# A change to a kernel

A Trainium2 kernel in Tile for eight cores. Each change is traced through the code before it is run; then its result is given, and at the end why.

## The inputs

From the reference program:

~~~python
kernel_name = 'mk_flamingo_gated_d1_seqx_r4_2a2c68'
~~~

The reference program's inputs, by name, type and shape, before any split over the cores:

~~~text
x: bfloat16 [4, 1024, 256]
ctx_1024: bfloat16 [4, 77, 256]
g_xattn: bfloat16 [1]
g_ffn: bfloat16 [1]
L0_xattn_W_q: bfloat16 [256, 256]
L0_xattn_b_q: bfloat16 [256]
L0_xattn_W_k: bfloat16 [256, 256]
L0_xattn_b_k: bfloat16 [256]
L0_xattn_W_v: bfloat16 [256, 256]
L0_xattn_b_v: bfloat16 [256]
L0_xattn_W_o: bfloat16 [256, 256]
L0_xattn_b_o: bfloat16 [256]
L0_ffn_ln_g: bfloat16 [256]
L0_ffn_ln_b: bfloat16 [256]
L0_ffn_Wr: bfloat16 [256, 7]
L0_ffn_W1: bfloat16 [7, 256, 1024]
L0_ffn_W3: bfloat16 [7, 256, 1024]
L0_ffn_W2: bfloat16 [7, 1024, 256]
L0_ffn_W1s: bfloat16 [256, 1024]
L0_ffn_W3s: bfloat16 [256, 1024]
L0_ffn_W2s: bfloat16 [1024, 256]
~~~

## The kernel

This version passes the check below.

~~~python
from concourse import mybir
from concourse.replica_groups import get_cc_xor_peer_info
import concourse.bass as bass
F32 = mybir.dt.float32
F16 = mybir.dt.float16
BF = mybir.dt.bfloat16
FR = mybir.dt.float32r
U32 = mybir.dt.uint32
AF = mybir.ActivationFunctionType
ALU = mybir.AluOpType
AX = mybir.AxisListType
B, S, D, T = 4, 1024, 256, 77
TP = 78
H, E, FF = 16, 7, 1024
CAPACITY = 732
EARLY = 5
EPS = 1e-5
GROUP = [list(range(8))]
NF = 2 * B * E
ET = mybir.EngineType
MANUAL = {ET.PE, ET.DVE, ET.Activation}
def input_shard_spec():
    return {}
def kernel(tc, ins, outs):
    nc = tc.nc
    out = outs[0]
    V, A, P, PE, SP = nc.vector, nc.scalar, nc.gpsimd, nc.tensor, nc.sync
    pid = nc.partition_id()
    with tc.sbuf_pool(name="const", bufs=1) as cp, tc.sbuf_pool(name="wts", bufs=1) as wp, tc.psum_pool(
        name="ps", bufs=1
    ) as ps:
        def bank(tag, dt=F32):
            return ps.tile([128, 512 if dt == F32 else 1024], dt, tag=tag, name="ps" + tag, bufs=2)
        def xbank(dt=F32):
            return bank("X", dt)
        ap_ctx = tc.sbuf_pool(name="attn", bufs=1)
        ap = ap_ctx.__enter__()
        order = tc.manual_schedule(engines=MANUAL | {ET.SP, ET.Pool})
        order.__enter__()
        xt = cp.tile([128, B, D], BF, name="xt")
        xv = ins["x"][:].rearrange("b (p c) d -> p b c d", c=8)
        ctx_sb = ap.tile([T, B, D], BF, name="ctx_sb")
        w_sb = {}
        for n in ("W_k", "W_q", "W_v", "W_o"):
            w_sb[n] = ap.tile([128, 2, D], BF, name=n)
        def load_w(n, q=SP):
            q.dma_start(out=w_sb[n][:], in_=ins["L0_xattn_" + n][:].rearrange("(k p) i -> p k i", p=128))
        brow = ap.tile([1, 2, H, 32], BF, name="brow")
        V.memset(brow[:, :, :, 16:32], 0.0)
        V.memset(brow[:, 0, :, 16:17], -4.0)
        rows = ap.tile([1, 4, D], BF, name="rows")
        gs = ap.tile([1, 2], BF, name="gs")
        idb = cp.tile([128, 128], BF, name="idb")
        P.memset(idb[:], 0.0)
        P.affine_select(out=idb[:], in_=idb[:], pattern=[[-1, 128]], base=0, channel_multiplier=1,
                        compare_op=ALU.not_equal, fill=1.0)
        A.preload_act_table_set("exp_and_others")
        A.dma_start(out=ctx_sb[:], in_=ins["ctx_1024"][:].rearrange("b t d -> t b d"))
        load_w("W_k", A)
        for b in (0, 2):
            SP.dma_start(out=xt[:, b : b + 2].unsqueeze(2), in_=xv[:, b : b + 2, bass.ds(pid, 1), :])
        load_w("W_q")
        SP.dma_start(out=brow[:, 0, :, 0:16], in_=ins["L0_xattn_b_k"][:].rearrange("(o h d) -> o h d", o=1, d=16))
        SP.dma_start(out=brow[:, 1, :, 0:16], in_=ins["L0_xattn_b_q"][:].rearrange("(o h d) -> o h d", o=1, d=16))
        load_w("W_v")
        load_w("W_o")
        SP.dma_start(out=rows[:, 2, :], in_=ins["L0_ffn_ln_g"][:].unsqueeze(0))
        SP.dma_start(out=rows[:, 3, :], in_=ins["L0_ffn_ln_b"][:].unsqueeze(0))
        SP.dma_start(out=rows[:, 0, :], in_=ins["L0_xattn_b_v"][:].unsqueeze(0))
        SP.dma_start(out=gs[:, 0:1], in_=ins["g_xattn"][:].unsqueeze(0))
        SP.dma_start(out=gs[:, 1:2], in_=ins["g_ffn"][:].unsqueeze(0))
        SP.dma_start(out=rows[:, 1, :], in_=ins["L0_xattn_b_o"][:].unsqueeze(0))
        wr_sb = ap.tile([128, 2, E], BF, name="wr_sb")
        SP.dma_start(out=wr_sb[:], in_=ins["L0_ffn_Wr"].rearrange("(k p) e -> p k e", p=128))
        w1s = wp.tile([128, 2, FF], BF, name="w1s")
        w3s = wp.tile([128, 2, FF], BF, name="w3s")
        w2s = wp.tile([128, 8, D], BF, name="w2s")
        SP.dma_start(out=w1s[:], in_=ins["L0_ffn_W1s"].rearrange("(k p) f -> p k f", p=128))
        SP.dma_start(out=w3s[:], in_=ins["L0_ffn_W3s"].rearrange("(k p) f -> p k f", p=128))
        SP.dma_start(out=w2s[:], in_=ins["L0_ffn_W2s"].rearrange("(k p) d -> p k d", p=128))
        w1, w3, w2 = [], [], []
        def load_expert(e, pool):
            t = pool[:, e - EARLY] if e >= EARLY else pool.tile([128, 6, FF], BF, name=f"we_{e}")
            t1, t3, t2 = t[:, 0:2], t[:, 2:4], t[:, 4:6].rearrange("p k (c d) -> p (k c) d", d=D)
            SP.dma_start(out=t1, in_=ins["L0_ffn_W1"][e].rearrange("(k p) f -> p k f", p=128))
            SP.dma_start(out=t3, in_=ins["L0_ffn_W3"][e].rearrange("(k p) f -> p k f", p=128))
            SP.dma_start(out=t2, in_=ins["L0_ffn_W2"][e].rearrange("(k p) d -> p k d", p=128))
            w1.append(t1)
            w3.append(t3)
            w2.append(t2)
        for e in range(EARLY):
            load_expert(e, wp)
        hm = ap.tile([128, 4], F32, name="hm")
        P.memset(hm[:], 0.25)
        P.affine_select(out=hm[:], in_=hm[:], pattern=[[-32, 4]], base=0, channel_multiplier=1, compare_op=ALU.is_ge, fill=0.0)
        P.affine_select(out=hm[:], in_=hm[:], pattern=[[32, 4]], base=31, channel_multiplier=-1, compare_op=ALU.is_ge, fill=0.0)
        hmb = hm[:].unsqueeze(2).to_broadcast([128, 4, TP])
        mhalf = cp.tile([128, 2], F32, name="mhalf")
        P.memset(mhalf[:], -0.5)
        ones = cp.tile([128, 128], BF, name="ones")
        V.memset(ones[:], 1.0)
        wkT = ap.tile([128, 2, H, 32], BF, name="wkT")
        V.memset(wkT[:, :, :, 16:32], 0.0)
        wqT = ap.tile([128, 2, H, 32], FR, name="wqT")
        V.memset(wqT[:, :, :, 16:32].bitcast(F32), 0.0)
        ctxT = ap.tile([128, 2, B, TP], BF, name="ctxT")
        V.memset(ctxT[:, :, :, T:TP], 0.0)
        mps = [ap.tile([128, H, 32], F16, name=f"mp{i}") for i in range(2)]
        for m in mps:
            V.memset(m[:], 0.0)
        zrow = cp.tile([1, 512], BF, name="zrow")
        V.memset(zrow[:], 0.0)
        idf = cp.tile([128, 128], F32, name="idf")
        idh = cp.tile([128, 128], F16, name="idh")
        V.tensor_copy(idf[:], idb[:])
        V.tensor_copy(idh[:], idb[:])
        every = [cp.tile([128, 8, D], BF, name=f"every{b}") for b in range(B)]
        vh = ap.tile([T, B, H, 17], F16, name="vh")
        P.memset(vh[:, :, :, 16:17], 1.0)
        P.memset(every[0][:].bitcast(F32), 0.0)
        def transpose_w(n, p):
            for k in range(2):
                for o in range(2):
                    PE.transpose(p[:, k * 256 + o * 128 : k * 256 + o * 128 + 128],
                                 w_sb[n][:, o, k * 128 : k * 128 + 128], idb[:])
        def keep_warm(n, at=None):
            p = live[at] if at else bank("B")
            for _ in range(n):
                PE.matmul(p[:, 256:384], ones[:], ones[:], start=True, stop=True)
        live = {}
        keep_warm(17)
        cps = xbank(BF)
        cpv = cps[:, 0 : 2 * B * TP].rearrange("p (k b t) -> p k b t", k=2, b=B)
        for k in range(2):
            for b in range(B):
                PE.transpose(cpv[:, k, b, 0:T], ctx_sb[:, b, k * 128 : k * 128 + 128], idb[0:T, 0:T])
        for k in range(2):
            A.activation(ctxT[:, k, :, 0:T], cpv[:, k, :, 0:T], AF.Copy)
        p = xbank(BF)
        transpose_w("W_k", p)
        A.activation(wkT[:].rearrange("p k h d -> p (k h) d")[:, :, 0:16],
                     p[:, 0:512].rearrange("p (h d) -> p h d", d=16), AF.Copy)
        one = ones[0:1, 0:1]
        cv = cp.tile([128, 16], F32, name="cv")
        gz = cp.tile([128, 2], F32, name="gz")
        tg = cp.tile([128, 2], F32, name="tg")
        def biases():
            cvp = live["biases"] = bank("Y")
            for i in range(2):
                for c in range(4):
                    PE.matmul(cvp[:, 4 * i + c : 4 * i + c + 1], brow[:, i, 4 * c : 4 * c + 4, :].rearrange("o h d -> o (h d)"),
                              one, start=True, stop=True)
            A.activation(cv[:, 0:8], cvp[:, 0:8], AF.Copy)
        def queries_w():
            p = xbank(BF)
            keep_warm(5)
            transpose_w("W_q", p)
            A.activation(wqT[:].rearrange("p k h d -> p (k h) d")[:, :, 0:16],
                         p[:, 0:512].rearrange("p (h d) -> p h d", d=16), AF.Copy)
        KA = ap.tile([128, 4, B, TP], F32, name="KA")
        KAb = [ap.tile([128, 4, 4, TP], FR, name=f"KAb{b}", tag="KAb", bufs=3) for b in range(3)]
        kps = {}
        def key_mm(c):
            kp = kps[c] = bank("AB"[c % 2])
            for k in range(2):
                PE.matmul(kp[:, 0 : B * TP], wkT[:, k, 4 * c : 4 * c + 4, :].rearrange("p h d -> p (h d)"),
                          ctxT[:, k].rearrange("p b t -> p (b t)"), start=(k == 0), stop=(k == 1))
        def key_act(c):
            A.activation(KA[:, c].rearrange("p b t -> p (b t)"), kps[c][:, 0 : B * TP], AF.Identity, bias=cv[:, c : c + 1])
        def key_dve(c):
            V.scalar_tensor_tensor(KAb[0][:, c], kps[c][:, 0:TP].unsqueeze(1).to_broadcast([128, 4, TP]), cv[:, c : c + 1], hmb,
                                   op0=ALU.add, op1=ALU.mult)
        wvT = ap.tile([128, 2, D], BF, name="wvT")
        woT = ap.tile([128, 2, D], FR, name="woT")
        def values_w():
            p = xbank(BF)
            transpose_w("W_v", p)
            A.activation(wvT[:].rearrange("p k d -> p (k d)"), p[:, 0:512], AF.Copy)
        st = ap.tile([128, B, 6], F32, name="st")
        mv = ap.tile([128, B, 2], F32, name="mv")
        rstd = ap.tile([128, B], F32, name="rstd")
        xn = ap.tile([128, B, D], F32, name="xn")
        xnT = ap.tile([128, 2, 512], FR, name="xnT")
        QA = ap.tile([128, 4, 512], FR, name="QA")
        def stats(hf):
            for b in (2 * hf, 2 * hf + 1):
                V.bn_stats(st[:, b], xt[:, b])
        def spread(hf):
            for b in (2 * hf, 2 * hf + 1):
                V.bn_aggr(mv[:, b], st[:, b])
            bs = slice(2 * hf, 2 * hf + 2)
            V.tensor_scalar(rstd[:, bs], mv[:, bs, 1], EPS, None, op0=ALU.add)
            P.tensor_tensor(rstd[:, bs], rstd[:, bs], mhalf[:], op=ALU.pow)
        def normed(*bs):
            for b in bs:
                V.tensor_scalar(xn[:, b], xt[:, b], mv[:, b, 0:1], rstd[:, b : b + 1], op0=ALU.subtract, op1=ALU.mult)
        def normedT(hf):
            hs = slice(256 * hf, 256 * hf + 256)
            two = [xbank(), xbank()]
            for b in (2 * hf, 2 * hf + 1):
                for k in range(2):
                    PE.transpose(two[k][:, (b % 2) * 128 : (b % 2) * 128 + 128], xn[:, b, k * 128 : k * 128 + 128], idf[:])
            A.activation(xnT[:, 0, hs], two[0][:, 0:256], AF.Copy)
            V.tensor_copy(xnT[:, 1, hs], two[1][:, 0:256])
        def queries_mm(hf):
            hs = slice(256 * hf, 256 * hf + 256)
            for c2 in range(2):
                qp = live["q", hf, c2] = xbank()
                for c in (2 * c2, 2 * c2 + 1):
                    for k in range(2):
                        PE.matmul(qp[:, (c % 2) * 256 : (c % 2) * 256 + 256],
                                  wqT[:, k, 4 * c : 4 * c + 4, :].rearrange("p h d -> p (h d)"), xnT[:, k, hs],
                                  start=(k == 0), stop=(k == 1))
        def queries_out(hf):
            hs = slice(256 * hf, 256 * hf + 256)
            for c in range(4):
                src = live["q", hf, c // 2][:, (c % 2) * 256 : (c % 2) * 256 + 256]
                if hf and c < 2:
                    V.tensor_scalar(QA[:, c, hs], src, cv[:, 4 + c : 5 + c], None, op0=ALU.add)
                else:
                    A.activation(QA[:, c, hs], src, AF.Identity, bias=cv[:, 4 + c : 5 + c])
        def columns():
            p = live["columns"] = bank("Y")
            for i, r in enumerate((2, 3, 0)):
                for k in range(2):
                    PE.matmul(p[:, 2 * i + k : 2 * i + k + 1], rows[:, r, 128 * k : 128 * k + 128], one, start=True, stop=True)
            PE.matmul(p[:, 6:8], ones[0:1, :], gs[:], start=True, stop=True)
            A.activation(cv[:, 8:16], p[:, 0:8], AF.Copy)
            A.activation(gz[:], p[:, 0:2], AF.Copy, scale=(1.0 + EPS) ** -0.5)
            A.activation(tg[:], cv[:, 14:16], AF.Tanh)
        def values(b2):
            vp = xbank() if b2 else bank("Y")
            for b in (2 * b2, 2 * b2 + 1):
                for k in range(2):
                    PE.matmul(vp[0:T, (b % 2) * 256 : (b % 2) * 256 + 256], ctxT[:, k, b, 0:T], wvT[:, k],
                              start=(k == 0), stop=(k == 1))
            vv = vp[0:T, :].rearrange("p (b h d) -> p (b h) d", b=2, d=16)
            vhv = vh[:, 2 * b2 : 2 * b2 + 2].rearrange("p b h d -> p (b h) d")[:, :, 0:16]
            A.activation(vhv, vv, AF.Copy)
        bvB = ap.tile([128, 2, 128], FR, name="bvB")
        xb = wqT[:].rearrange("p k h d -> p (k h d)").bitcast(F32).rearrange("p (b d) -> p b d", b=B)
        bias_sb = ap.tile([128, D], F32, name="bias_sb")
        def prep_wo():
            p = xbank(BF)
            transpose_w("W_o", p)
            A.activation(woT[:].rearrange("p k d -> p (k d)"), p[:, 0:512], AF.Copy)
        def prep_o():
            p = live["bo"] = xbank()
            for k in range(2):
                PE.matmul(p[:, 0:D], bvB[:, k], woT[:, k], start=(k == 0), stop=False)
            PE.matmul(p[:, 0:D], ones[0:1, :], rows[:, 1, :], start=False, stop=True)
        def prep_x():
            A.activation(bias_sb[:], live["bo"][:, 0:D], AF.Copy, scale=tg[:, 0:1])
            for b in range(B):
                P.tensor_tensor(xb[:, b], xt[:, b], bias_sb[:], op=ALU.add)
        gwr = ap.tile([128, 2, 8], F32, name="gwr")
        g12 = ap.tile([128, 2, 16], FR, name="g12")
        bB = ap.tile([128, 2, 128], BF, name="bB")
        br8 = ap.tile([128, 8], F32, name="br8")
        iota = cp.tile([128, 128], BF, name="iota")
        slot1 = cp.tile([128, 1], F32, name="slot1")
        iota7 = cp.tile([128, E], F32, name="iota7")
        tri = cp.tile([128, 128], BF, name="tri")
        ramp = cp.tile([128, 16], BF, name="ramp")
        below = cp.tile([128, 8], BF, name="below")
        tb = cp.tile([128, 8, 128], BF, name="tb")
        def prep_pool():
            P.tensor_copy(bvB[:], cv[:, 12:14].unsqueeze(2).to_broadcast([128, 2, 128]))
            P.memset(gwr[:], 0.0)
            P.iota(iota7[:], pattern=[[1, E]], base=0, channel_multiplier=0, allow_small_or_imprecise_dtypes=True)
            for k in range(2):
                P.tensor_scalar(gwr[:, k, 0:E], wr_sb[:, k], gz[:, k : k + 1], None, op0=ALU.mult)
            P.tensor_copy(g12[:, :, 0:8], gwr[:])
            P.tensor_tensor(g12[:, :, 8:16], gwr[:], g12[:, :, 0:8].bitcast(F32), op=ALU.subtract)
            P.tensor_copy(bB[:], cv[:, 10:12].unsqueeze(2).to_broadcast([128, 2, 128]))
        def prep_router():
            p = xbank()
            for k in range(2):
                PE.matmul(p[:, 0:E], bB[:, k], wr_sb[:, k], start=(k == 0), stop=(k == 1))
            V.memset(br8[:, E:8], -1e30)
            V.tensor_copy(br8[:, 0:E], p[:, 0:E])
        def prep_positions():
            P.iota(slot1[:], pattern=[[0, 1]], base=1, channel_multiplier=1, allow_small_or_imprecise_dtypes=True)
            P.memset(tri[:], 1.0)
            P.affine_select(out=tri[:], in_=tri[:], pattern=[[1, 128]], base=0, channel_multiplier=-1,
                            compare_op=ALU.is_gt, fill=0.0)
            P.iota(iota[:], pattern=[[1, 128]], base=1, channel_multiplier=0, allow_small_or_imprecise_dtypes=True)
            P.memset(ramp[:, 0:8], 1.0)
            P.memset(ramp[:, 8:16], 0.0)
            P.tensor_copy(below[:], ramp[:, bass.ds(8 - pid, 8)])
        def prep_blocks(c0, c1):
            P.tensor_tensor(tb[:, c0:c1], idb[:].unsqueeze(1).to_broadcast([128, c1 - c0, 128]),
                            below[:, c0:c1].unsqueeze(2).to_broadcast([128, c1 - c0, 128]), op=ALU.mult)
        X1 = cp.tile([128, B, D], F32, name="X1")
        st2 = ap.tile([128, B, 6], F32, name="st2")
        mv2 = ap.tile([128, B, 2], F32, name="mv2")
        rstd2 = ap.tile([128, B], F32, name="rstd2")
        nmr = ap.tile([128, B], F32, name="nmr")
        zb = cp.tile([128, B, D], BF, name="zb")
        hT = cp.tile([128, 2, 512], BF, name="hT")
        lg = ap.tile([128, B, 8], F32, name="lg")
        top = cp.tile([128, B, 8], F32, name="top")
        tix = ap.tile([128, B, 8], U32, name="tix")
        oh = cp.tile([128, 2, B, E], BF, name="oh")
        def s1_mm(b, c, tag="A"):
            p = live["s1", b, c] = bank(tag)
            PE.matmul(p[:, 0 : 4 * TP], QA[:, c, 128 * b : 128 * b + 128], KAb[b][:, c].rearrange("p i t -> p (i t)"),
                      start=True, stop=True)
        def s1_max(b, c):
            with nc.allow_low_precision(reason="the max is rounded to float16"):
                V.tensor_reduce(mps[b % 2][:, 4 * c : 4 * c + 4, 16],
                                live["s1", b, c][:, 0 : 4 * TP].rearrange("p (i t) -> p i t", t=TP)[:, :, 0:T],
                                axis=AX.X, op=ALU.max)
        def s1(b, r):
            for c in (2 * r, 2 * r + 1):
                s1_mm(b, c)
                s1_max(b, c)
        def mt(b, r):
            if r == 0:
                live["mt", b] = bank("Y", F16)
                live["q2", b] = ap.tile([128, 4, 128], FR, name="q2", tag="q2", bufs=2)
                live["PT", b] = ap.tile([T, 4, 4, 128], F16, name="PT", tag="PT", bufs=2)
            p, q2 = live["mt", b], live["q2", b]
            for c in (2 * r, 2 * r + 1):
                PE.transpose(p[:, 128 * c : 128 * c + 128], mps[b % 2][:, 4 * c : 4 * c + 4, :].rearrange("p h d -> p (h d)"), idh[:])
            cs = slice(2 * r, 2 * r + 2)
            V.tensor_tensor(q2[:, cs], p[:, 256 * r : 256 * r + 256].rearrange("p (c t) -> p c t", c=2),
                            QA[:, cs, 128 * b : 128 * b + 128].bitcast(F32), op=ALU.add)
        def s2(b, r):
            q2, PT = live["q2", b], live["PT", b]
            for c in (2 * r, 2 * r + 1):
                p = bank("B")
                for i in range(4):
                    PE.matmul(p[0:T, 128 * i : 128 * i + 128], KAb[b][:, c, i, 0:T], q2[:, c, :], start=True, stop=True)
                A.activation(PT[:, c].rearrange("p i t -> p (i t)"), p[0:T], AF.Exp)
        def pv(b, r):
            PT = live["PT", b]
            if r == 0:
                live["pv", b] = bank("Y")
            for h in range(8 * r, 8 * r + 8):
                PE.matmul(live["pv", b][:, 17 * h : 17 * h + 17], PT[:, h // 4, h % 4, :], vh[:, b, h, :], start=True, stop=True)
        def norm1(b):
            n = live["pv", b][:, 0 : 16 * 17].rearrange("p (h d) -> p h d", d=17)
            live["rec", b] = rec = ap.tile([128, H], F32, name="rec", tag="rec", bufs=2)
            V.reciprocal(rec[:], n[:, :, 16])
        def norm2(b):
            n = live["pv", b][:, 0 : 16 * 17].rearrange("p (h d) -> p h d", d=17)
            live["at", b] = at = ap.tile([128, H, 16], F32, name="at", tag="at", bufs=2)
            V.tensor_tensor(at[:], n[:, :, 0:16], live["rec", b][:].unsqueeze(2).to_broadcast([128, H, 16]), op=ALU.mult)
        def norm(b):
            norm1(b)
            norm2(b)
        def trans(b, on_act=True):
            at = live["at", b]
            p = bank("Y") if b == 3 else xbank()
            for k in range(2):
                PE.transpose(p[:, 128 * k : 128 * k + 128], at[:, 8 * k : 8 * k + 8].rearrange("p h d -> p (h d)"), idf[:])
            aT = ap.tile([128, 2, 128], FR, name="aT", tag="aT", bufs=2)
            aTf = aT[:].rearrange("p k t -> p (k t)")
            if on_act:
                A.activation(aTf, p[:, 0:256], AF.Copy)
            else:
                V.tensor_copy(aTf, p[:, 0:256])
            live["aT", b] = aT
        def proj_mm(b):
            aT = live["aT", b]
            p = live["proj", b] = xbank() if b == 0 else bank("A" if b == 1 else "Y")
            for k in range(2):
                PE.matmul(p[:, 0:D], aT[:, k], woT[:, k], start=(k == 0), stop=(k == 1))
        def x1(b):
            V.scalar_tensor_tensor(X1[:, b], live["proj", b][:, 0:D], tg[:, 0:1], xb[:, b], op0=ALU.mult, op1=ALU.add)
        def bn(b):
            V.bn_stats(st2[:, b], X1[:, b])
        def aggr(b):
            V.bn_aggr(mv2[:, b], st2[:, b])
        def power(b, n=1):
            V.tensor_scalar(rstd2[:, b : b + n], mv2[:, b : b + n, 1], EPS * EPS / (1.0 + EPS), None, op0=ALU.add)
            P.tensor_tensor(rstd2[:, b : b + n], rstd2[:, b : b + n], mhalf[:, 0:n], op=ALU.pow)
        def proj_out(b):
            x1(b)
            bn(b)
            aggr(b)
            power(b)
        def zed(b):
            z = xn[:, b]
            V.tensor_scalar(z, X1[:, b], mv2[:, b, 0:1], rstd2[:, b : b + 1], op0=ALU.subtract, op1=ALU.mult)
            live["z", b] = z
        def copied(b):
            A.activation(zb[:, b], live["z", b], AF.Copy)
        def zedT(b, on_act=True):
            z = live["z", b]
            p = xbank()
            for k in range(2):
                PE.transpose(p[:, 128 * k : 128 * k + 128], z[:, 128 * k : 128 * k + 128], idf[:])
            z1 = xnT[:, :, 128 * b : 128 * b + 128]
            pk = p[:, 0:256].rearrange("p (k t) -> p k t", k=2)
            if on_act:
                A.activation(z1, pk, AF.Copy)
            else:
                V.tensor_copy(z1, pk)
            live["zp", b] = p, z1
        def rest(b):
            p, z1 = live["zp", b]
            z2 = ap.tile([128, 2, 128], FR, name="z2", tag="z2", bufs=3)
            V.tensor_tensor(z2[:], p[:, 0:256].rearrange("p (k t) -> p k t", k=2), z1.bitcast(F32), op=ALU.subtract)
            live["zz", b] = z1, z2
        def hT_of(b, on_act=False, ks=(0, 1)):
            p, z1 = live["zp", b]
            for k in ks:
                if on_act:
                    A.activation(hT[:, k, 128 * b : 128 * b + 128], z1[:, k].bitcast(F32), AF.Identity, scale=gz[:, k : k + 1],
                                 bias=cv[:, 10 + k : 11 + k])
                    continue
                P.tensor_scalar(hT[:, k, 128 * b : 128 * b + 128], z1[:, k].bitcast(F32), gz[:, k : k + 1], cv[:, 10 + k : 11 + k],
                                op0=ALU.mult, op1=ALU.add)
        def route(b, n=0):
            z1, z2 = live["zz", b]
            lgp = bank("Y")
            for k in range(2):
                PE.matmul(lgp[:, 0:16], z1[:, k], g12[:, k], start=(k == 0), stop=False, skip_group_check=True)
                fill(n)
            for k in range(2):
                PE.matmul(lgp[:, 0:8], z2[:, k], g12[:, k, 0:8], start=False, stop=(k == 1), skip_group_check=True)
                if k == 0:
                    fill(n)
            live["lgp", b] = lgp
        def lg1(b):
            V.tensor_tensor(lg[:, b], live["lgp", b][:, 0:8], br8[:], op=ALU.add)
        def lg2(b):
            V.tensor_tensor(lg[:, b], live["lgp", b][:, 8:16], lg[:, b], op=ALU.add)
        def topk(*bs):
            for b in bs:
                V.max(top[:, b], lg[:, b])
            for b in bs:
                V.max_index(tix[:, b], top[:, b], lg[:, b])
            for b in bs:
                V.tensor_tensor(oh[:, :, b, :], tix[:, b, 0:2].unsqueeze(2).to_broadcast([128, 2, E]),
                                iota7[:].unsqueeze(1).to_broadcast([128, 2, E]), op=ALU.is_equal)
        stats(0)
        spread(0)
        P.memset(every[1][:].bitcast(F32), 0.0)
        def keys(b):
            if b == 3:
                KAb.append(ap.tile([128, 4, 4, TP], FR, name="KAb3", tag="KAb", bufs=3))
            for c in range(4):
                P.tensor_tensor(KAb[b][:, c], KA[:, c, b].unsqueeze(1).to_broadcast([128, 4, TP]), hmb, op=ALU.mult)
        us = cp.tile([128, 8, 512], BF, name="us")
        late = []
        def products(n, eng=None):
            for _ in range(n):
                dst, a, b = late.pop(0)
                (eng or P).tensor_tensor(dst, a, b, op=ALU.mult)
        todo = [(b, j, part, i, k) for b in range(B) for j in range(2) for part in range(2) for i in range(4) for k in range(2)]
        def fill(n):
            for _ in range(n):
                b, j, part, i, k = todo.pop(0)
                if part == i == k == 0:
                    tag = "AB"[j]
                    live["sh", b, j] = bank(tag), bank(tag)
                p, w, f = live["sh", b, j][part], (w1s, w3s)[part], 4 * j + i
                PE.matmul(p[:, 128 * i : 128 * i + 128], w[:, k, f * 128 : f * 128 + 128],
                          hT[:, k, 128 * b : 128 * b + 128], start=(k == 0), stop=(k == 1))
        def fill_to(b, j):
            while todo and todo[0][:2] <= (b, j):
                fill(1)
        def sh_act(b, j, on_pool=False):
            fill_to(b, j)
            pa, pb = live["sh", b, j]
            sg = cp.tile([128, 512], BF, name="sg", tag="sg", bufs=4)
            A.activation(sg[:], pa[:], AF.Silu)
            dst, sgv = us[:, 4 * j : 4 * j + 4, 128 * b : 128 * b + 128], sg[:].rearrange("p (f t) -> p f t", f=4)
            if on_pool:
                sv = cp.tile([128, 512], BF, name="sv", tag="sv", bufs=4)
                A.activation(sv[:], pb[:], AF.Copy)
                late.append((dst, sgv, sv[:].rearrange("p (f t) -> p f t", f=4)))
            else:
                V.tensor_tensor(dst, sgv, pb[:].rearrange("p (f t) -> p f t", f=4), op=ALU.mult)
        def sh_down(b):
            live["shd", b] = acc = bank("Y")[:, 0:D]
            for f in range(8):
                PE.matmul(acc, us[:, f, b * 128 : b * 128 + 128], w2s[:, f], start=(f == 0), stop=(f == 7))
        def sh_add(b):
            V.scalar_tensor_tensor(X1[:, b], live["shd", b], tg[:, 1:2], X1[:, b], op0=ALU.mult, op1=ALU.add)
        queries_w()
        for c in range(2):
            key_mm(c)
        biases()
        key_act(0)
        stats(1)
        normed(0, 1)
        spread(1)
        normedT(0)
        key_act(1)
        key_dve(0)
        key_mm(2)
        key_mm(3)
        key_act(2)
        key_act(3)
        keys(1)
        keys(2)
        for c in (1, 2, 3):
            key_dve(c)
        queries_mm(0)
        keep_warm(8, "biases")
        queries_out(0)
        s1_mm(0, 0)
        s1_mm(0, 1)
        keep_warm(3, "biases")
        s1_mm(0, 2, "B")
        keep_warm(3, "biases")
        s1_mm(0, 3, "B")
        for c in range(3):
            s1_max(0, c)
        values_w()
        mt(0, 0)
        s1_mm(1, 0)
        s1_mm(1, 1)
        s1_max(0, 3)
        s2(0, 0)
        s1_max(1, 0)
        mt(0, 1)
        columns()
        prep_wo()
        s1_max(1, 1)
        normed(2)
        normed(3)
        prep_pool()
        for t in every[2:4]:
            P.memset(t[:].bitcast(F32), 0.0)
        prep_positions()
        values(0)
        s2(0, 1)
        mt(1, 0)
        normedT(1)
        s1(1, 1)
        queries_mm(1)
        s2(1, 0)
        queries_out(1)
        mt(1, 1)
        keys(3)
        s1(2, 0)
        prep_o()
        s2(1, 1)
        mt(2, 0)
        s1(2, 1)
        pv(0, 0)
        pv(0, 1)
        norm(0)
        prep_x()
        s2(2, 0)
        mt(2, 1)
        s1(3, 0)
        trans(0)
        s2(2, 1)
        mt(3, 0)
        s1(3, 1)
        proj_mm(0)
        pv(1, 0)
        pv(1, 1)
        s2(3, 0)
        x1(0)
        norm1(1)
        mt(3, 1)
        values(1)
        bn(0)
        norm2(1)
        aggr(0)
        power(0)
        prep_blocks(0, 5)
        s2(3, 1)
        A.preload_act_table_set("silu_and_others")
        trans(1, False)
        pv(2, 0)
        pv(2, 1)
        norm1(2)
        proj_mm(1)
        zed(0)
        norm2(2)
        pv(3, 0)
        x1(1)
        zedT(0)
        pv(3, 1)
        trans(2)
        keep_warm(8)
        hT_of(0, True, (1,))
        hT_of(0, False, (0,))
        bn(1)
        norm1(3)
        aggr(1)
        power(1)
        norm2(3)
        proj_mm(2)
        prep_blocks(5, 8)
        rest(0)
        fill(6)
        trans(3)
        x1(2)
        zed(1)
        fill(6)
        zedT(1)
        bn(2)
        proj_mm(3)
        fill(4)
        sh_act(0, 0, True)
        aggr(2)
        power(2)
        hT_of(1)
        x1(3)
        bn(3)
        prep_router()
        route(0, 2)
        zed(2)
        aggr(3)
        rest(1)
        power(3)
        fill(10)
        sh_act(0, 1, True)
        zedT(2, False)
        hT_of(2)
        fill(6)
        route(1, 2)
        zed(3)
        rest(2)
        for b in (0, 1):
            lg1(b)
        for b in (0, 1):
            lg2(b)
        fill(4)
        sh_act(1, 0, True)
        fill(4)
        zedT(3, False)
        hT_of(3)
        fill(6)
        route(2, 2)
        rest(3)
        sh_act(1, 1, True)
        fill(4)
        route(3, 2)
        topk(0, 1)
        products(1)
        fill_to(2, 0)
        for b in (2, 3):
            lg1(b)
        for b in (2, 3):
            lg2(b)
        topk(2, 3)
        gate = cp.tile([128, 2, B], F32, name="gate")
        gd = cp.tile([128, B], F32, name="gd")
        V.tensor_tensor(gd[:], top[:, :, 0], top[:, :, 1], op=ALU.subtract)
        products(1, V)
        sh_act(2, 0)
        A.activation(gd[:], gd[:], AF.Tanh, scale=0.5)
        V.tensor_scalar(gate[:, 0], gd[:], 0.5, 0.5, op0=ALU.mult, op1=ALU.add)
        V.tensor_scalar(gate[:, 1], gd[:], -0.5, 0.5, op0=ALU.mult, op1=ALU.add)
        fill_to(2, 1)
        for b in range(B):
            copied(b)
        oa = cp.tile([128, 8, NF], BF, name="oa")
        ohf = oh[:].rearrange("p k b e -> p (k b e)")
        with tc.collective(replica_groups=GROUP, shared_outs=[oa[:]], sems=1) as cc:
            (recv,) = cc.sems
            cc.remote_dma_broadcast_einops(oa[:], ohf, remote_sem=recv, repeat="R p f -> S p R f")
            cc.wait_inc(recv, 16, acquire=[oa[:]])
        ap_ctx.__exit__(None, None, None)
        fp_ctx = tc.sbuf_pool(name="ffn", bufs=1, reuse_waits="tile")
        fp = fp_ctx.__enter__()
        order.__exit__(None, None, None)
        cnt = fp.tile([128, NF], BF, name="cnt")
        def counts():
            with nc.allow_low_precision(reason="small integers"):
                V.tensor_reduce(cnt[:], oa[:].rearrange("p c f -> p f c"), axis=AX.X, op=ALU.add)
        kp2 = fp.tile([128, 2, B, E], BF, name="kp2")
        kk = fp.tile([128, B, E], BF, name="kk")
        kkf = kk[:].rearrange("p b e -> p (b e)")
        loc = fp.tile([128, B, E], F32, name="loc")
        def ranks_mm():
            live["pp"] = pp = xbank()
            for c in range(8):
                PE.matmul(pp[:, 0:NF], tb[:, c], oa[:, c], start=(c == 0), stop=False, skip_group_check=True)
        def ranks_mm2():
            pp = live["pp"]
            PE.matmul(pp[:, 0:NF], tri[:], cnt[:], start=False, stop=False, skip_group_check=True)
            for s in range(1, 8):
                PE.matmul(pp[:, E * s : NF], ones[:], cnt[:, 0 : NF - E * s], start=False, stop=(s == 7), skip_group_check=True)
        def kept():
            V.scalar_tensor_tensor(kp2[:].rearrange("p k b e -> p (k b e)"), live["pp"][:, 0:NF], float(CAPACITY), ohf,
                                   op0=ALU.is_lt, op1=ALU.mult)
            V.tensor_tensor(kk[:], kp2[:, 0], kp2[:, 1], op=ALU.add)
        def local_mm():
            live["lp"] = lp = xbank()
            PE.matmul(lp[:, 0 : B * E], tri[:], kkf, start=True, stop=False, skip_group_check=True)
            for s in range(1, 4):
                PE.matmul(lp[:, E * s : B * E], ones[:], kkf[:, 0 : (B - s) * E], start=False, stop=(s == 3), skip_group_check=True)
        def local():
            V.scalar_tensor_tensor(loc[:].rearrange("p b e -> p (b e)"), live["lp"][:, 0 : B * E], 1.0, kkf,
                                   op0=ALU.add, op1=ALU.mult)
        lgs = fp.tile([128, E, 2, B], BF, name="lgs")
        lgT = fp.tile([2 * B * E, 128], BF, name="lgT")
        lgD = tc.dram_tile([2 * B * E, 128], BF, name="lgD")
        lgB = fp.tile([128, E, 2, 512], BF, name="lgB")
        def slot_gates():
            gk2 = fp.tile([128, 2, B, E], F32, name="gk2")
            P.tensor_copy(lgs[:, :, 0, :], loc[:].rearrange("p b e -> p e b"))
            P.tensor_tensor(gk2[:], kp2[:], gate[:].unsqueeze(3).to_broadcast([128, 2, B, E]), op=ALU.mult)
            P.tensor_tensor(lgs[:, :, 1, :], gk2[:, 0].rearrange("p b e -> p e b"), gk2[:, 1].rearrange("p b e -> p e b"), op=ALU.add)
        def slots_mm():
            p = xbank(BF)
            PE.transpose(p[0 : 2 * B * E, 0:128], lgs[:].rearrange("p e g b -> p (e g b)"), idb[:])
            A.activation(lgT[:], p[0 : 2 * B * E, 0:128], AF.Copy)
            SP.dma_start(out=lgD, in_=lgT[:])
            for e0, e1 in ((0, 3), (3, 7)):
                SP.dma_start(out=lgB[:, e0:e1].rearrange("p e g t -> p (e g t)"),
                             in_=lgD[e0 * 2 * B : e1 * 2 * B, :].rearrange("r t -> (r t)").partition_broadcast(128))
        def back(e):
            V.scalar_tensor_tensor(dT[:, e], lgB[:, e, 0], slot1[:], lgB[:, e, 1], op0=ALU.is_equal, op1=ALU.mult)
        def silu_mul(dst, pa, pb):
            sg = fp.tile([128, 512], BF, name="sg", tag="sg", bufs=3)
            A.activation(sg[:], pa, AF.Silu)
            V.tensor_tensor(dst, sg[:], pb, op=ALU.mult)
        dm = fp.tile([128, B, E, 128], BF, name="dm")
        dT = fp.tile([128, E, 512], BF, name="dT")
        he = fp.tile([128, 2, E, 128], BF, name="he")
        def onehots(e):
            V.tensor_tensor(dm[:, :, e, :], iota[:].unsqueeze(1).to_broadcast([128, B, 128]),
                            loc[:, :, e].unsqueeze(2).to_broadcast([128, B, 128]), op=ALU.is_equal)
        def dispatch(e0, n):
            p = xbank()
            for k in range(2):
                for b in range(B):
                    PE.matmul(p[:, 256 * k : 256 * k + n * 128], zb[:, b, k * 128 : k * 128 + 128],
                              dm[:, b, e0 : e0 + n, :].rearrange("p e c -> p (e c)"), start=(b == 0), stop=(b == B - 1))
            for k in range(2):
                dst, src = he[:, k, e0 : e0 + n, :].rearrange("p e c -> p (e c)"), p[:, 256 * k : 256 * k + n * 128]
                if e0 == 0 and k == 0:
                    V.tensor_scalar(dst, src, gz[:, k : k + 1], cv[:, 10 + k : 11 + k], op0=ALU.mult, op1=ALU.add)
                else:
                    A.activation(dst, src, AF.Identity, scale=gz[:, k : k + 1], bias=cv[:, 10 + k : 11 + k])
        def up(e, half):
            if half == 0:
                live["ue", e] = fp.tile([128, 8, 128], BF, name="ue", tag="ue", bufs=2)
            ue = live["ue", e]
            pa, pb = bank("A"), bank("B")
            for w, p in ((w1[e], pa), (w3[e], pb)):
                for i in range(4):
                    f = 4 * half + i
                    for k in range(2):
                        PE.matmul(p[:, i * 128 : i * 128 + 128], w[:, k, f * 128 : f * 128 + 128], he[:, k, e, :],
                                  start=(k == 0), stop=(k == 1))
            silu_mul(ue[:, 4 * half : 4 * half + 4, :].rearrange("p f c -> p (f c)"), pa[:], pb[:])
        def down(e):
            ue = live["ue", e]
            yp = xbank()
            for f in range(8):
                PE.matmul(yp[:, 0:D], ue[:, f], w2[e][:, f], start=(f == 0), stop=(f == 7))
            ye = fp.tile([128, D], BF, name=f"ye{e}")
            A.activation(ye[:], yp[:, 0:D], AF.Copy)
            live["ye", e] = ye
        def shared_part(b, f0, f1):
            if f0 == 0:
                live["acc", b] = bank("A")[:, 0:D]
            for f in range(f0, f1):
                PE.matmul(live["acc", b], us[:, f, b * 128 : b * 128 + 128], w2s[:, f], start=(f == 0), stop=False)
        def combine(b):
            acc = live["acc", b] if b == 2 else bank("Y")[:, 0:D]
            if b == 3:
                for f in range(8):
                    PE.matmul(acc, us[:, f, b * 128 : b * 128 + 128], w2s[:, f], start=(f == 0), stop=False)
            if b == 2:
                shared_part(2, 3, 8)
            for e in range(E):
                if b == 0 and e == E - 1:
                    shared_part(2, 0, 3)
                PE.matmul(acc, dT[:, e, b * 128 : b * 128 + 128], live["ye", e][:], start=(b < 2 and e == 0), stop=(e == E - 1))
            V.scalar_tensor_tensor(fin[b][:], acc, tg[:, 1:2], X1[:, b], op0=ALU.mult, op1=ALU.add)
        most = fp.tile([1, 1], mybir.dt.int32, name="most")
        def most_taken():
            p = xbank()
            for b in range(B):
                PE.matmul(p[0:1, 0:E], ones[:, 0:1], kk[:, b], start=(b == 0), stop=(b == B - 1))
            V.tensor_reduce(most[:], p[0:1, 0:E], axis=AX.X, op=ALU.max)
        def extra_pass(q):
            locq = fp.tile([128, B, E], F32, name=f"locq{q}")
            gkf = fp.tile([128, E, B], F32, name=f"gkf{q}")
            V.tensor_scalar(locq[:], loc[:], -128.0 * q, None, op0=ALU.add)
            V.tensor_copy(gkf[:], lgs[:, :, 1, :])
            for e in range(E):
                for b in range(B):
                    V.tensor_scalar(dm[:, b, e, :], iota[:], locq[:, b, e : e + 1], None, op0=ALU.is_equal)
                dispatch(e, 1)
                for half in range(2):
                    up(e, half)
                yq = fp.tile([128, D], BF, name="yq", tag="yq", bufs=2)
                yp = xbank()
                for f in range(8):
                    PE.matmul(yp[:, 0:D], live["ue", e][:, f], w2[e][:, f], start=(f == 0), stop=(f == 7))
                A.activation(yq[:], yp[:, 0:D], AF.Copy)
                for b in range(B):
                    V.tensor_scalar(dm[:, b, e, :], iota[:], locq[:, b, e : e + 1], gkf[:, e, b : b + 1],
                                    op0=ALU.is_equal, op1=ALU.mult)
                p = xbank(BF)
                for b in range(B):
                    PE.transpose(p[:, 128 * b : 128 * b + 128], dm[:, b, e, :], idb[:])
                dq = fp.tile([128, 512], BF, name="dq", tag="dq", bufs=2)
                V.tensor_copy(dq[:], p[:, 0:512])
                for b in range(B):
                    acc = bank("Y")[:, 0:D]
                    PE.matmul(acc, dq[:, 128 * b : 128 * b + 128], yq[:], start=True, stop=True)
                    V.scalar_tensor_tensor(X1[:, b], acc, tg[:, 1:2], X1[:, b], op0=ALU.mult, op1=ALU.add)
        fin = [fp.tile([128, D], BF, name=f"fin{b}") for b in range(B)]
        gather = tc.collective(replica_groups=GROUP, shared_outs=[t[:] for t in every], sems=B)
        cc = gather.__enter__()
        def send():
            for arm in tc.SwitchCoreId([ET.Pool, ET.SP]):
                rank = arm.logical % 8
                peer = get_cc_xor_peer_info(arm.logical, rank, node_id_4=arm.node_id_4)
                for b in range(B):
                    cc.remote_dma(every[b][:, rank, :], fin[b][:], remote_sem=cc.sems[b], pid=peer.peer_pid,
                                  routing_id=peer.peer_routing_id, dma_engine_mask=peer.peer_dma_mask)
                if rank == 0:
                    inc = sum(get_cc_xor_peer_info(arm.logical + r, r, node_id_4=arm.node_id_4).peer_dma_mask.bit_count()
                              for r in range(8))
                    for b in range(B):
                        cc.wait_inc(cc.sems[b], inc, acquire=[every[b][:]])
                        SP.dma_start(out=out[b].rearrange("(p c) d -> p c d", c=8), in_=every[b][:])
        with tc.manual_schedule(engines=MANUAL):
            counts()
            sh_down(0)
            ranks_mm()
            products(1, V)
            fill(6)
            ranks_mm2()
            kept()
            sh_act(2, 1, True)
            sh_act(3, 0, True)
            local_mm()
            products(1, V)
            local()
            onehots(0)
            sh_down(1)
            slot_gates()
            fill(2)
            dispatch(0, 1)
            onehots(1)
            onehots(2)
            fill_to(3, 1)
            slots_mm()
            sh_act(3, 1, True)
            products(3)
            wlate = fp.tile([128, E - EARLY, 6, FF], BF, name="wlate")
            P.tensor_copy(wlate[0:1, :, :, 0:1], lgB[0:1, E - 1, 1, 0 : 6 * (E - EARLY)].rearrange("p (e k) -> p e k", k=6).unsqueeze(3))
            for e in range(EARLY, E):
                load_expert(e, wlate)
            dispatch(1, 1)
            up(0, 0)
            dispatch(2, 1)
            up(0, 1)
            onehots(3)
            for e in range(1, E + 1):
                if e < E:
                    up(e, 0)
                    if e + 3 < E:
                        onehots(e + 3)
                    if e == 3:
                        most_taken()
                    if e % 2 == 0 and e + 1 < E:
                        dispatch(e + 1, min(2, E - e - 1))
                    up(e, 1)
                down(e - 1)
                if e in (2, 3):
                    sh_add(e - 2)
                if e >= 2:
                    back(e - 2)
        over = nc.values_load(most[0:1, 0:1], min_val=0, max_val=B * 128)
        def finish():
            cc.rebase()
            with tc.manual_schedule(engines=MANUAL):
                back(E - 1)
                for b in range(B):
                    combine(b)
            send()
        with tc.If(over <= 128, preferred_fallthrough_block=True) as within:
            finish()
        with within.Else():
            extra_pass(1)
            with tc.If(over > 256):
                extra_pass(2)
            with tc.If(over > 384):
                extra_pass(3)
            finish()
        gather.__exit__(None, None, None)
        fp_ctx.__exit__(None, None, None)
~~~

## The check

Each version is built for the chip and then run in the instruction-level simulator with its race detector on. The run must end, and the outputs must be finite and agree with the reference within bounds. A version can fail by a data race, a semaphore race, a deadlock, NaN or inf, wrong values, a read of memory that it has not written, or a refusal by the build. The simulator fills memory that was never written with NaN and refuses most reads of bytes that still belong to an earlier tile. Tile gives a tile its slot at its first write; tiles of one tag take their slots in the order in which the code first writes them, while other ready work may be reordered; a deadlock over slots is found when the kernel is built.

## Change 1, to the kernel above

~~~diff
--- before.py
+++ after.py
@@ -503,24 +503,22 @@
         queries_mm(0)
         keep_warm(8, "biases")
         queries_out(0)
-        s1_mm(0, 0)
-        s1_mm(0, 1)
-        keep_warm(3, "biases")
-        s1_mm(0, 2, "B")
-        keep_warm(3, "biases")
-        s1_mm(0, 3, "B")
+        for c in range(4):
+            s1_mm(0, c, "AABB"[c])
+            if c < 3:
+                keep_warm(3, "biases")
+        columns()
         for c in range(3):
             s1_max(0, c)
+        mt(0, 0)
         values_w()
-        mt(0, 0)
+        prep_wo()
+        keep_warm(2, "columns")
         s1_mm(1, 0)
         s1_mm(1, 1)
         s1_max(0, 3)
-        s2(0, 0)
         s1_max(1, 0)
         mt(0, 1)
-        columns()
-        prep_wo()
         s1_max(1, 1)
         normed(2)
         normed(3)
@@ -528,11 +526,12 @@
         for t in every[2:4]:
             P.memset(t[:].bitcast(F32), 0.0)
         prep_positions()
+        s2(0, 0)
         values(0)
+        normedT(1)
+        mt(1, 0)
+        s1(1, 1)
         s2(0, 1)
-        mt(1, 0)
-        normedT(1)
-        s1(1, 1)
         queries_mm(1)
         s2(1, 0)
         queries_out(1)
~~~

### Trace

1. Hunks in order.
 - Hunk 1, first part: the four `s1_mm(0, c)` calls become a loop with tags `"AABB"[c]`, and `keep_warm(3, "biases")` runs after c = 0, 1, 2. `columns()` (tag Y) moves up, before the `s1_max(0, ·)` calls.
 - Hunk 1, second part: `mt(0, 0)` (Y, q2, PT) precedes `values_w()` (X). `prep_wo()` (X) moves up, and `keep_warm(2, "columns")` is new. `s2(0, 0)` (B) leaves, as do the old `columns()` and `prep_wo()`.
 - Hunk 2: `s2(0, 0)` lands before `values(0)`. The order is then `normedT(1)` (X), `mt(1, 0)` (Y), `s1(1, 1)` (A), `s2(0, 1)` (B).

2. Tags of the loop. c = 0, 1 give "A" and c = 2, 3 give "B", as the removed calls did. The A tiles so far are kps[0] and kps[2], read by `key_act` and `key_dve`, all written earlier. The B tiles are two warm-up tiles, then kps[1] and kps[3], with the same readers. So s1(0,0..3) find four banks whose readers precede them on ACT and DVE. Closed by `for c in (1, 2, 3): key_dve(c)` above `queries_mm(0)`.

3. Does the third `keep_warm` disturb the biases? It writes `p[:, 256:384]` of the Y tile, while `cvp[:, 0:8]` was copied to `cv` in `biases()`. A `start=True` matmul clears written-bits over its bank, as the Trainium skill's PSUM page states, but no accumulation group is open there. Harmless.

4. Y slots, two of them. Old first-write order: biases, mt0, columns, values0, mt1. New: biases s0, columns s1, mt0 s0, values0 s1, mt1 s0, mt2 s1, pv0 s0.
 - mt0 needs biases finished: its last access is the c = 2 `keep_warm`, earlier on PE.
 - values0 needs columns finished: two ACT reads of `p`, then `keep_warm(2, "columns")`, all before `values(0)`.
 - mt1 needs the DVE add of `mt(0, 1)`, which stands before `normed(2)`.
 - mt2 needs the ACT copy of `values(0)`; pv0 needs the add of `mt(1, 1)`.
 Every release comes from an instruction earlier in its queue, and none waits on the tile it frees.

5. Is the new write into the columns bank ordered against ACT? `A.activation(cv[:, 8:16], p[:, 0:8], AF.Copy)` and the `gz` read share the bank with columns 256:384. The Trainium skill says such a PE write against an ACT read collides even at disjoint columns. Tile orders any two engines on one bank of one tensor, so the PE write waits for both ACT reads. Those follow `queries_out(0)` and need only earlier PE work. No cycle, and columns 0:8 are already read.

6. Inputs of the moved `columns()` and `prep_wo()`. rows 2, 3, 0, `gs` and `W_o` are loaded by SP into bufs=1 tiles before any compute, and those DMAs wait on no consumer. `one` is `ones[0:1, 0:1]`, set by V. `tg` reads `cv[:, 14:16]` after its copy. The loads may delay ACT, never block it.

7. `mt(0, 0)` ahead of `values_w()`. PE transposes mps[0] heads 0..7, written by s1_max(0,0) and (0,1), which precede it. The DVE add follows s1_max(0,2) and needs only those transposes. Then s1(1,0) and s1(1,1) take the A banks freed by s1_max(0,0) and (0,1). `mt(0, 1)` needs s1_max(0,2) and (0,3), both earlier on DVE. Closed.

8. X slots: q(0,0), q(0,1), values_w, prep_wo, two of `normedT(1)`, two of `queries_mm(1)`: sequence unchanged. values_w and prep_wo wait on `queries_out(0)`; `normedT(1)` waits on their ACT copies. `queries_mm(1)` waits for one ACT and one DVE copy, each standing before it and requiring only the transposes.

9. Late `s2(0, 0)`: could holding its B banks stall anyone? Its two B tiles need s1_max(0,2) and (0,3), done earlier. No other B tile is first written in between. `s2(0, 1)` then needs the two Exp reads, ahead of `values(0)` on ACT. The PE run is s2(0,0), values0, normedT(1), mt(1,0), s1(1,2), s1(1,3), s2(0,1). The DVE run is normed(2), normed(3), copy, add, two maxima. Each wait points backwards.

10. Rotating tiles. q2 has two buffers: q2(1) takes the second, and q2(2) is written after `s2(0, 1)`. PT(2) comes after `pv(0, 1)`. KAb3 reuses KAb0, whose last reader `s2(0, 1)` precedes `keys(3)`; nothing before that PE read needs `keys(3)`. mps[0] is rewritten by `s1(2, 0)`, after `mt(0, 1)`.

11. Readers of the moved results. `prep_pool()` uses `cv[:, 12:14]` and `gz` after `columns()`; `values(0)` uses wvT after `values_w()`; `prep_o()` uses woT and bvB later. xb still overwrites wqT only after `queries_mm(1)`. No operand is new in kind, and no SBUF grows.

12. The change permutes independent work, and the slot chains stay acyclic. The riskiest new access is `keep_warm(2, "columns")`, closed by the bank ordering in step 5 and by its place before `values(0)`. The forecast is a pass.

Verdict before the run: it passes the check (chance of passing: 93 in 100).

### Result

The version passed the check.

## Why change 1 passed

A near version read memory that it had not written, or went out of bounds:

~~~text
concourse.bass_interp.WorkerFailure: Worker process crashed during simulation: 1 (exit code 1), 2 (exit code 1), 3 (exit code 1), 4 (exit code 1), 5 (exit code 1), 6 (exit code 1), 7 (exit code 1), 8 (exit code 1)
Worker 1 raised RuntimeError: Attempt to read data for sbuf tensor cv_241 (id: 41) accessed memory that's uninitialized
(The other workers' errors are in this exception's `raised`, and on stderr.)
~~~

From that version to this one:

~~~diff
--- before.py
+++ after.py
@@ -230,5 +230,5 @@
             A.activation(tg[:], cv[:, 14:16], AF.Tanh)
         def values(b2):
-            vp = xbank()
+            vp = xbank() if b2 else bank("Y")
             for b in (2 * b2, 2 * b2 + 1):
                 for k in range(2):
@@ -504,38 +504,37 @@
         keep_warm(8, "biases")
         queries_out(0)
-        s1_mm(0, 0)
-        s1_mm(0, 1)
-        keep_warm(3, "biases")
-        s1_mm(0, 2, "B")
-        keep_warm(3, "biases")
-        s1_mm(0, 3, "B")
+        for c in range(4):
+            s1_mm(0, c, "AABB"[c])
+            if c < 3:
+                keep_warm(3, "biases")
+        columns()
         for c in range(3):
             s1_max(0, c)
+        mt(0, 0)
         values_w()
-        mt(0, 0)
+        prep_wo()
+        keep_warm(2, "columns")
         s1_mm(1, 0)
         s1_mm(1, 1)
-        prep_wo()
         s1_max(0, 3)
-        s2(0, 0)
         s1_max(1, 0)
         mt(0, 1)
+        s1_max(1, 1)
         normed(2)
         normed(3)
-        s1_max(1, 1)
         prep_pool()
         for t in every[2:4]:
             P.memset(t[:].bitcast(F32), 0.0)
         prep_positions()
+        s2(0, 0)
+        values(0)
         normedT(1)
-        s2(0, 1)
-        columns()
         mt(1, 0)
         s1(1, 1)
+        s2(0, 1)
         queries_mm(1)
         s2(1, 0)
         queries_out(1)
         mt(1, 1)
-        values(0)
         keys(3)
         s1(2, 0)
~~~

The break that the near version shows is a reader of `cv[:, 8:16]` placed ahead of its only writer. `biases()` fills `cv[:, 0:8]`. The other eight columns come only from `A.activation(cv[:, 8:16], p[:, 0:8], AF.Copy)` inside `columns()`. `prep_pool()` opens with `P.tensor_copy(bvB[:], cv[:, 12:14]...)`, later reads `cv[:, 10:12]`, and also needs `gz`, which `columns()` writes too.

In the passing version `columns()` stands straight after the `s1_mm` loop, well before `prep_pool()`, so the ACT write is traced before the Pool read and becomes its dependency. In the near version `columns()` stood after `prep_pool()`, `normedT(1)` and `s2(0, 1)`. The message names tensor `cv_241` as uninitialized. It does not name the reader; that copy is likely, as the first access coded to columns 8 to 15. A read coded before its write has no producer to wait for. This rule follows from the code order and fits the message.

The early `columns()` also holds a Y bank. The order biases, columns, mt0, values0, mt1 stays free of a cycle, because each release stands earlier in its own engine's queue. `keep_warm(2, "columns")` writes 256:384 of that bank, and Tile orders it after the two ACT reads of `p`.

The trace in hindsight. Step 11 decided it: "`prep_pool()` uses `cv[:, 12:14]` and `gz` after `columns()`" is the order the near version lacked. Steps 4 and 5 hold for the Y slots and the shared bank. Step 12 ranks `keep_warm(2, "columns")` as the riskiest access, whereas the near run shows the risk at `cv`.

Step 6 is false in "before any compute": `V.memset(brow...)` and `P.affine_select` on `idb` are coded before those loads. Step 12 is false in "permutes independent work": the `keep_warm` matmuls there go from 3 + 3 = 6 to 9 + 2 = 11, so five are added. Neither alters the outcome. The result settles the slot cycle and the bank order for the build and the simulator; a chip is not run.

To carry over. When a schedule edit moves a helper that writes part of a shared tile, such as `columns()` for `cv[:, 8:16]`, list every helper that reads those columns and check that each one still stands after it in the code.
